# A change to a kernel

A Trainium2 kernel in raw Bass. Each change is traced through the code before it is run; then its result is given, and at the end why.

## The inputs

From the reference program:

~~~python
kernel_name = 'mk_cond_resid_d4_seqx_r4_8e9143'
~~~

The reference program's inputs, by name, type and shape:

~~~text
x: float32 [16, 256, 256]
itok_B_0_7: int32 [16]
condB_zX: float32 [16]
condB_zY: float32 [16]
condB_zR: float32 [16]
fside_BxSxS_0: float32 [16, 256, 256]
itok_B_18_1004: int32 [16]
itok_B_0_2: int32 [16]
L0_cond_weight: float32 [8, 256, 256]
L0_cond_bias: float32 [8, 256]
L2_cond_Wq: float32 [256, 256]
L2_cond_bq: float32 [256]
L2_cond_Wk: float32 [256, 256]
L2_cond_bk: float32 [256]
L2_cond_Wv: float32 [256, 256]
L2_cond_bv: float32 [256]
L2_cond_Wo: float32 [256, 256]
L2_cond_bo: float32 [256]
L2_cond_b_prev: float32 [1, 1, 256]
L2_cond_b_self: float32 [1, 1, 256]
L3_cond_wi: float32 [5, 256, 1024]
L3_cond_wo: float32 [5, 1024, 256]
L3_cond_swi: float32 [2, 256, 1024]
L3_cond_swo: float32 [2, 1024, 256]
L3_cond_g1: float32 [768, 256]
L3_cond_g2: float32 [256, 3]
~~~

## The kernel

This version passes the check below. Parts that the changes do not touch are left out, as marked.

~~~python
from contextlib import ExitStack
import numpy as np
import concourse.bass as bass
from concourse import mybir
ALU = mybir.AluOpType
ACT = mybir.ActivationFunctionType
F32 = mybir.dt.float32
F32R = mybir.dt.float32r
BF16 = mybir.dt.bfloat16
F16 = mybir.dt.float16
I32 = mybir.dt.int32
AX_X = mybir.AxisListType.X
P = 128
B = 16
S = 256
D = 256
C = D // P
H = 16
DH = D // H
SCALE = 1.0 / DH ** 0.5
HALF = H // 2
F = 1024
FC = F // P
NE = 3
CHOSEN = 2
STEPS = 4
LSTEPS = NE * STEPS
VW = 3 * DH + 1
Q_BANDS = [0, 0, 0, 1, 1, 2]
K_BANDS = [0, 1, 2, 0, 1, 0]
MASK_ROW = len(Q_BANDS) * DH
ROWS_MAX = MASK_ROW + 1
# ... lines 33 to 62 stand in the diff
ACT_FREES = ("E", "m", "q", "ks", "vs")
def family(name):
    if name in FAMILIES:
        return name, 0
    return (name[0], int(name[1:])) if name[0] in FAMILIES and name[1:].isdigit() else (None, 0)
RING = [x for x in PE_BODY if family(x)[0]]
assert len(RING) % 2 == 0 and len(RING) == sum(FAMILIES.values())
# ... lines 70 to 76 stand in the diff
FIRST, LAST = 2, B
def in_turn(i, names):
    for name in names:
        if not isinstance(i, int) or 0 <= i - lag(name) < B:
            yield name, i - lag(name)
NPROB = 3
BEHIND = 2
HI_DVE = (11, 13, 15)
LO_DVE = (1, 3, 5, 7) + HI_DVE
# ... lines 86 to 92 stand in the diff
        return
    eng.wait_ge(sem, value)
def build(nc, x, side, seq_len, subject, label, z, w0, b0, wqkvo, vecs, wi, wo, swi, swo,
          g1, g2, consts, iota, out):
    with ExitStack() as ctx:
        def sb(name, shape, dt=F32):
            return ctx.enter_context(nc.sbuf_tensor(name, shape, dt))
        def bank(name):
            return ctx.enter_context(nc.psum_tensor(name, [P, 512], F32))
        def sem(name):
            return ctx.enter_context(nc.semaphore(name))
        exp_hi = sb("exp_hi", [P, NE, 2 * C * F], F32R)
        exp_lo = sb("exp_lo", [P, NE, 2 * C * F], F32R)
        raw = sb("raw", [P, C * F])
        lin_hi = sb("lin_hi", [P, 4, C * D], F32R)
        lin_lo = sb("lin_lo", [P, 4, C * D], F32R)
        gate1 = sb("gate1", [P, NE * C, D])
        gate2 = sb("gate2", [P, C, 3])
        ident = sb("ident", [P, P])
        ident_half = sb("ident_half", [P, P], BF16)
        head_ones = sb("head_ones", [P, C * H])
        ones = sb("ones", [P, 1])
        lap_mats = sb("lap_mats", [P, C * P], F32R)
        vec = sb("vec", [P, C, NVEC])
# ... lines 117 to 129 left out
        att = sb("att", [P, C, D])
        ak_hi = sb("ak_hi", [P, C, S], F32R)
        ak_lo = sb("ak_lo", [P, C, S], F32R)
# ... lines 133 to 139 left out
        react = sb("react", [P, C, S])
# ... lines 141 to 145 left out
        x2b = sb("x2b", [P, C, S])
# ... lines 147 to 157 left out
        m_parts = sb("m_parts", [P, C, 2, 3 * HALF], BF16)
        m_rest = sb("m_rest", [P, C, HALF])
        max_rows = sb("max_rows", [3 * HALF, S], BF16)
# ... lines 161 to 179 left out
        pv = ctx.enter_context(nc.psum_tensor("pv", [P, C, 512], F32))
        pv_bank = [pv[:, t, :] for t in range(C)]
# ... lines 182 to 197 left out
        raw_in = [sem(f"raw{n}_in") for n in range(STEPS)]
# ... lines 199 to 239 left out
        att_done = sem("att_done")
        half_done = sem("half_done")
        att_turned = sem("att_turned")
        att_hi_done = sem("att_hi_done")
        att_split = sem("att_split")
        wo_done = sem("wo_done")
        shared_hi = sem("shared_hi")
        w_split = sem("w_split")
        chosen_hi = sem("chosen_hi")
        hid_filled = sem("hid_filled")
        hid_hi_done = sem("hid_hi_done")
        hid_split = sem("hid_split")
        step_done = sem("step_done")
        e_out_done = sem("e_out_done")
        gate_done = sem("gate_done")
        gate_relu = sem("gate_relu")
        logits_done = sem("logits_done")
        logits_read = sem("logits_read")
        gate_exp = sem("gate_exp")
        gate_set = sem("gate_set")
        scaled = sem("scaled")
        chosen_added = sem("chosen_added")
        mix_link = sem("mix_link")
# ... lines 263 to 268 stand in the diff
            return front_bank[RING.index(name) % 2]
        def chunked(t):
            return t[:, 0:C * S].rearrange("p (c t) -> p c t", c=C)
        def wait_filled(eng, i, name):
            kind, n = family(name)
            wait(eng, filled[kind], FAMILIES[kind], i, n + 1)
        def wait_freed(eng, i, name):
            kind, n = family(name)
            wait(eng, freed[kind], FAMILIES[kind], i, n + 1)
        def wait_prob_split(eng, i, h):
            if h in LO_DVE:
                wait(eng, prob_split_dve, N_LO_DVE[-1], i, N_LO_DVE[h])
            else:
                wait(eng, prob_split_pool, N_LO_POOL[-1], i, N_LO_POOL[h])
        def chosen_piece(n):
            size, source = C * F // STEPS, raw[:, n % STEPS * C * F // STEPS:(n % STEPS + 1) * C * F // STEPS]
            if n < STEPS:
                at = slice(n * F // STEPS, (n + 1) * F // STEPS)
                hi, lo = (part[:, CHOSEN, 0:C * F].rearrange("p (k f) -> p k f", k=C)[:, :, at] for part in (exp_hi, exp_lo))
                return hi, lo, source.rearrange("p (k f) -> p k f", k=C)
            at = slice(C * F + (n - STEPS) * size, C * F + (n - STEPS + 1) * size)
            return exp_hi[:, CHOSEN, at], exp_lo[:, CHOSEN, at], source
        def shared_piece(n):
# ... lines 292 to 299 left out
        def _(sp):
# ... lines 301 to 311 left out
            def load_wi(kind):
                for n in range(STEPS):
                    sp.dma_start(raw[:, n * C * F // STEPS:(n + 1) * C * F // STEPS].rearrange("p (k f) -> p k f", k=C),
                                 wi[bass.ds(kind, 1), :, n * F // STEPS:(n + 1) * F // STEPS].rearrange("o (k p) f -> p (o k) f", p=P)
                                 ).then_inc(raw_in[n], 16)
            def load_wo(kind, n):
                sp.dma_start(raw[:, n * C * F // STEPS:(n + 1) * C * F // STEPS].rearrange("p (f d) -> p f d", d=D),
                             wo[bass.ds(kind, 1), n * F // STEPS:(n + 1) * F // STEPS, :].rearrange("o (f p) d -> p (o f) d", p=P)
                             ).then_inc(raw_in[n], 16)
            def load_shared(n):
                e, half, (_, at) = n // 4, n % 2, shared_piece(n)
                if n % 4 < 2:
                    sp.dma_start(raw[:, at], swi[e, half * P:(half + 1) * P]).then_inc(shared_in[half], 16)
                else:
                    chunks = F // 2
                    sp.dma_start(raw[:, at].rearrange("p (f d) -> p f d", d=D),
                                 swo[e, half * chunks:(half + 1) * chunks].rearrange("(f p) d -> p f d", p=P)).then_inc(shared_in[half], 16)
# ... lines 329 to 332 left out
            def stage(name, i):
                if name == "load":
# ... lines 335 to 340 left out
                    load_x(i)
                    load_s(i)
                    load_small(i, who)
                elif name == "E15":
                    wait_filled(sp, i, name)
                elif name == "kp":
                    sp.dma_start(k_rows[MASK_ROW:MASK_ROW + 1, :, :],
                                 mask_dram[bass.ds(i, 1), :].unsqueeze(1).to_broadcast([1, H, S])).then_inc(mask_placed, 16)
                    wait(sp, q_split, 1, i, 1)
                    place(q_rows, Q_BANDS, q_parts, 0, q_placed)
                    place(q_rows, Q_BANDS, q_parts, 1, q_placed)
                    place(q_rows, Q_BANDS, q_parts, 2, q_placed)
                    wait(sp, k_part_done, 2 * C, i, 2 * C)
                    place(k_rows, K_BANDS, k_parts, 0, k_placed)
                    place(k_rows, K_BANDS, k_parts, 1, k_placed)
                elif name == "k3":
                    wait(sp, k_split, 1, i, 1)
                    place(k_rows, K_BANDS, k_parts, 2, k_placed)
                elif name in ("m0", "m1"):
                    half = int(name[1])
                    wait_freed(sp, i, name)
                    sp.dma_start(q_rows[ROWS_MAX:ROWS_EXP, half * HALF:(half + 1) * HALF, :], max_rows[:, :]).then_inc(max_placed, 16)
                elif name == "wi_load":
# ... lines 364 to 371 stand in the diff
                elif name == "sum":
                    wait(sp, mixed, 1, i, 1)
                    sp.dma_start(out[bass.ds(i, 1)].rearrange("o (c p) t -> p (o c) t", p=P), e_out[:, CHOSEN, :, :]).then_inc(stored, 16)
            sp.dma_start(subject_sb[:, :], subject).then_inc(choice_in, 16)
            load_x(0)
            sp.wait_ge(choice_in, 16)
            load_w0(chooser(subject_sb, 0, w0.shape[0]))
            load_small(0, chooser(subject_sb, 0, w0.shape[0]))
            load_s(0)
            sp.dma_start(vec[:, :, :], vecs).then_inc(consts_in, 16)
            for n in LIN_ORDER:
                sp.dma_start(raw[:, n * C * D:(n + 1) * C * D].rearrange("p (k f) -> p k f", k=C),
                             wqkvo[n].rearrange("(k p) f -> p k f", p=P)).then_inc(lin_in, 16)
            sp.dma_start(x3T[:, 0, :], consts[:, P:3 * P]).then_inc(consts_in, 16)
            sp.dma_start(ident[:, :], consts[:, 0:P]).then_inc(consts_in, 16)
            sp.dma_start(iota_sb, iota).then_inc(consts_in, 16)
            sp.dma_start(len_sb[:, :], seq_len).then_inc(consts_in, 16)
            sp.dma_start(head_ones[:, :], consts[:, 3 * P:3 * P + C * H]).then_inc(consts_in, 16)
            sp.dma_start(label_sb[:, :], label).then_inc(choice_in, 16)
            sp.wait_ge(mask_set, 1)
            sp.dma_start(mask_dram, mask_rows).then_inc(stored, 16)
            sp.wait_ge(bias_done, 1)
            sp.wait_ge(lin_split, 2)
# ... lines 395 to 397 left out
            sp.dma_start(gate1[:, :, :], g1.rearrange("(k p) f -> p k f", p=P)).then_inc(gate_in, 16)
            sp.dma_start(gate2[:, :, :], g2.rearrange("(k p) f -> p k f", p=P)).then_inc(gate_in, 16)
# ... lines 400 to 402 left out
            for i in range(FIRST):
                for name, seq in in_turn(i, SP_FIRST):
                    if name in SP_BODY:
                        stage(name, seq)
                    if seq == 0 and name in SHARED_AT[1:-1]:
                        n = SHARED_AT.index(name) + 1
                        sp.wait_ge(w_split, n - 1)
# ... lines 410 to 420 left out
            sp.wait_ge(stored, 16 * (B + 1))
        @block.tensor
        def _(pe):
            def product(acc, w_hi, w_lo, a_hi, a_lo, first, last):
                nc.tensor.matmul(acc, w_hi, a_hi, start=first, stop=False)
                nc.tensor.matmul(acc, w_hi, a_lo, start=False, stop=False)
                return nc.tensor.matmul(acc, w_lo, a_hi, start=False, stop=last)
            def linear(n):
                return (lin_hi[:, n, :].rearrange("p (k f) -> p k f", k=C),
                        lin_lo[:, n, :].rearrange("p (k f) -> p k f", k=C))
            def feature_major(psum, w, a_hi, a_lo):
                for c in range(C):
                    for k in range(C):
                        last = product(psum[:, c * S:(c + 1) * S], w[0][:, k, c * P:(c + 1) * P],
                                       w[1][:, k, c * P:(c + 1) * P], a_hi[:, k, :], a_lo[:, k, :], k == 0, k == C - 1)
                return last
            def token_major(psum, w, a_hi, a_lo):
                for t in range(C):
                    for k in range(C):
                        last = product(psum[:, t * D:(t + 1) * D], a_hi[:, k, t * P:(t + 1) * P],
                                       a_lo[:, k, t * P:(t + 1) * P], w[0][:, k, :], w[1][:, k, :], k == 0, k == C - 1)
                return last
# ... lines 443 to 450 stand in the diff
                while True:
                    u -= 2
                    if u < 0:
                        u, turn = u + len(RING), turn - 1
                    seq = turn - lag(RING[u])
                    if not isinstance(seq, int) or 0 <= seq < B:
                        wait_freed(pe, seq, RING[u])
                        break
                    if turn < 0:
                        break
                return front_psum(name)
            def attend(i, h):
                wait_prob_split(pe, i, h)
                if h == 0:
                    wait(pe, v_split, 1, i, 1)
                if h == HALF:
                    wait(pe, pv_freed, 1, i, 1)
                for t in range(C):
                    acc = pv[:, t, (h % HALF) * VW:(h % HALF + 1) * VW]
                    for k in range(C):
                        at = k * S + t * P
                        nc.tensor.matmul(acc, prob_hi[:, h % NPROB, at:at + P], v_cols[:, k, h, :], start=(k == 0), stop=False)
# ... lines 473 to 475 left out
            def front(name, i):
                if name == "pvend":
# ... lines 478 to 481 left out
                if name == "x1":
                    wait(pe, in_split, 3, i, 2)
                    last = feature_major(psum, (p_hi, p_lo), x_hi, x_lo)
                elif name == "ks":
# ... lines 486 to 489 left out
                elif name == "lap":
# ... lines 491 to 495 left out
                elif name == "vs":
                    last = token_major(psum, linear(2), s_hi, s_lo)
                elif name == "kp":
                    wait(pe, x2_split, 1, i, 1)
                    last = feature_major(psum, linear(1), x_hi, x_lo)
                elif name == "vp":
# ... lines 502 to 512 left out
                        wait(pe, k_placed, 16 * 6, i, 16 * 6)
                        wait(pe, mask_placed, 16, i, 16)
                    for t in range(C):
                        last = nc.tensor.matmul(psum[:, t * S:(t + 1) * S], q_rows[0:ROWS_MAX, h, t * P:(t + 1) * P],
                                                k_rows[0:ROWS_MAX, h, :], start=True, stop=True)
                elif name in ("m0", "m1"):
                    half = int(name[1])
                    wait(pe, max_split, 2, i, half + 1)
                    for t in range(C):
                        last = nc.tensor.transpose(psum[0:3 * HALF, :].bitcast(BF16)[:, t * P:(t + 1) * P],
                                                   m_parts[:, t, half, :], ident_half[:, :])
                elif name[0] == "E":
                    h = int(name[1:])
                    if h % HALF == 0:
                        wait(pe, max_placed, 16 * 2, i, 16 * (1 + h // HALF))
                    for k in range(C):
                        last = nc.tensor.matmul(psum[:, k * S:(k + 1) * S], k_rows[0:ROWS_EXP, h, k * P:(k + 1) * P],
                                                q_rows[0:ROWS_EXP, h, :], start=True, stop=True)
                last.then_inc(filled[family(name)[0]], 1)
                if name[0] == "E" and int(name[1:]) >= BEHIND:
                    attend(i, int(name[1:]) - BEHIND)
            def hidden(s, j):
                e = s // STEPS
# ... lines 536 to 543 stand in the diff
                    wait(pe, hid_split, LSTEPS, j, s - 1)
                psum = hid_bank[s % 2]
                for f in range(2):
                    at = (2 * (s % STEPS) + f) * P
                    for k in range(C):
                        last = product(psum[:, f * S:(f + 1) * S], hi[:, k, at:at + P], lo[:, k, at:at + P],
                                       x3_hi[:, k, :], x3_lo[:, k, :], k == 0, k == C - 1)
                last.then_inc(hid_filled, 1)
            def project(s, j):
# ... lines 553 to 558 stand in the diff
                    wait(pe, e_out_done, NE, j, e)
                for f in range(2):
                    n = 2 * (s % STEPS) + f
                    if e == CHOSEN and f == 0:
                        wait(pe, w_split, PARTS, j, SHARED + STEPS + 1 + s % STEPS)
                    for c in range(C):
                        last = product(out_bank[c][:, 0:S], hi[:, n, c * P:(c + 1) * P], lo[:, n, c * P:(c + 1) * P],
                                       hid_hi[:, s % 2, f * S:(f + 1) * S], hid_lo[:, s % 2, f * S:(f + 1) * S],
                                       n == 0, n == FC - 1)
                last.then_inc(step_done, 1)
            def rest(name, j):
# ... lines 570 to 576 stand in the diff
                elif name[0] == "H":
                    hidden(int(name[1:]), j)
                elif name[0] == "P":
                    project(int(name[1:]), j)
                elif name == "gate":
                    wait(pe, gate_terms_done, 1, j, 1)
                    for c in range(C):
                        last = nc.tensor.matmul(out_bank[c][:, S:S + 1], gate_terms[:, c * P:(c + 1) * P], ones[:, :], start=True, stop=True)
                    last.then_inc(gate_done, 1)
                elif name == "logits":
                    wait(pe, gate_relu, 1, j, 1)
                    for c in range(C):
                        last = nc.tensor.matmul(out_bank[0][:, 0:3], gate_h[:, c, :], gate2[:, c, :],
                                                start=(c == 0), stop=(c == C - 1))
                    last.then_inc(logits_done, 1)
            def bias_products():
                pe.wait_ge(lin_in, 64)
                pe.wait_ge(consts_in, 16 * 6)
                for c in range(C):
                    for k in range(C):
                        at = k * D + c * P
                        nc.tensor.matmul(pv_bank[0][:, c:c + 1], raw[:, at:at + P], vec[:, k, B_SELF:B_SELF + 1],
                                         start=(k == 0), stop=(k == C - 1))
                for c in range(C):
                    for k in range(C):
                        at = C * D + k * D + c * P
                        last = nc.tensor.matmul(pv_bank[0][:, 2 + 2 * c:4 + 2 * c], raw[:, at:at + P],
                                                vec[:, k, B_PREV:B_PREV + 2], start=(k == 0), stop=(k == C - 1))
                last.then_inc(bias_done, 1)
            def setup_before(name):
# ... lines 607 to 609 left out
                elif name == "ks":
                    pe.wait_ge(lin_split, 2)
                elif name == "lap":
                    pe.wait_ge(consts_set, 1)
                elif name == "vs":
                    pe.wait_ge(lin_split, 4)
            def stage(name, seq):
                if family(name)[0] or name == "pvend":
                    front(name, seq)
                else:
                    rest(name, seq)
# ... lines 621 to 632 left out
        def _(act):
            def front(name, i):
                if name == "x_parts":
                    wait(act, x_in, 16, i, 16)
                    nc.scalar.activation(x_hi[:, :, :], x_raw[:, :, :], ACT.Copy).then_inc(in_hi, 1)
                elif name == "w_parts":
                    wait(act, w0_in, 16, i, 16)
                    nc.scalar.activation(p_hi[:, :, :], w0_raw[:, :, :], ACT.Copy).then_inc(in_hi, 1)
                elif name == "s_parts":
                    wait(act, s_in, 16, i, 16)
                    nc.scalar.activation(s_hi[:, :, :], s_raw[:, :, :], ACT.Copy).then_inc(in_hi, 1)
                elif name == "react":
                    wait_freed(act, i, "x1")
                    nc.scalar.activation(react[:, :, :], x1T[:, :, :], ACT.Identity, bias=z_mid[:, :], scale=z_neg[:, :]
                                         ).then_inc(react_done, 1)
                elif name == "ks":
                    wait_filled(act, i, name)
                    psum = chunked(front_psum(name))
                    for c in range(C):
                        last = nc.scalar.activation(ksT[:, c, :], psum[:, c, :], ACT.Identity, bias=ebias[:, 1, c:c + 1])
                    last.then_inc(freed["ks"], 1)
                elif name == "q":
                    wait_filled(act, i, name)
                    wait(act, qk_done, 1, i - 1, 1)
                    psum = chunked(front_psum(name))
                    for c in range(C):
                        last = nc.scalar.activation(q_full[:, c, :], psum[:, c, :], ACT.Identity, bias=ebias[:, 0, c:c + 1])
                    last.then_inc(freed["q"], 1)
                elif name == "qa":
                    wait_freed(act, i, "q")
                    nc.scalar.activation(q_parts[0], q_full[:, :, :], ACT.Copy).then_inc(q_part_done, 1)
                elif name == "qb":
                    wait(act, q_rest_done, 1, i, 1)
                    nc.scalar.activation(q_parts[1], q_rest[:, :, :], ACT.Copy).then_inc(q_part_done, 1)
                elif name == "x1_parts":
                    wait_freed(act, i, "x1")
                    nc.scalar.activation(x_hi[:, :, :], x1T[:, :, :], ACT.Copy).then_inc(x1_hi, 1)
                elif name == "x2_parts":
                    wait_freed(act, i, "lap")
                    nc.scalar.activation(x_hi[:, :, :], react[:, :, :], ACT.Copy).then_inc(x2_hi, 1)
                elif name == "kp":
                    wait_filled(act, i, name)
                    psum = chunked(front_psum(name))
                    for c in range(C):
                        nc.scalar.activation(k_parts[0][:, c, :], psum[:, c, :], ACT.Identity, bias=ebias[:, 2, c:c + 1]
                                             ).then_inc(k_part_done, 1)
                elif name == "kq":
                    wait_freed(act, i, "kp")
                    for c in range(C):
                        nc.scalar.activation(k_parts[1][:, c, :], k_rest[:, c, :], ACT.Copy).then_inc(k_part_done, 1)
                elif name == "vs":
# ... lines 684 to 686 left out
                    nc.scalar.activation(v_self[:, :, :], chunked(front_psum(name)), ACT.Copy).then_inc(freed["vs"], 1)
                elif name == "vp":
                    wait_filled(act, i, name)
                    psum = chunked(front_psum(name))
# ... lines 691 to 693 left out
                elif name == "x2b":
                    wait(act, x3_done, 1, i - 1, 1)
                    for c in range(C):
                        last = nc.scalar.activation(x2b[:, c, :], react[:, c, :], ACT.Identity, bias=vec[:, c, BO:BO + 1])
                    last.then_inc(x2b_done, 1)
                elif name in ("m0", "m1"):
                    half = int(name[1])
                    heads = slice(half * HALF, (half + 1) * HALF)
                    wait_filled(act, i, name)
                    wait(act, max_placed, 16 * 2, i, 16 * half)
                    nc.scalar.activation(max_rows[:, :], front_psum(name)[0:3 * HALF, :].bitcast(BF16)[:, 0:S], ACT.Copy).then_inc(freed["m"], 1)
                    wait(act, d_self_done, 2, i, half + 1)
                    nc.scalar.activation(p_self[:, :, heads], d_self[:, :, heads], ACT.Exp, scale=SCALE).then_inc(p_self_done, 1)
                elif name[0] == "E":
# ... lines 708 to 711 left out
                    psum = front_psum(name)
                    last = nc.scalar.activation(prob[:, h % NPROB, :], psum[:, :], ACT.Exp, scale=SCALE)
                    if h not in HI_DVE:
                        if h >= NPROB:
                            wait(act, pv_done, H, i, h - NPROB + 1)
                        last = nc.scalar.activation(prob_hi[:, h % NPROB, :], psum[:, :], ACT.Exp, scale=SCALE)
                    last.then_inc(freed["E"], 1)
            def shared_hi_part(n):
                to, at = shared_piece(n)
                act.wait_ge(shared_in[n % 2], 16 * (n // 2 + 1))
                nc.scalar.activation(exp_hi[:, n // 4, to], raw[:, at], ACT.Copy).then_inc(shared_hi, 1)
            def chosen_hi_part(n, j):
                wait(act, raw_in[n % STEPS], 32, j, 16 * (1 + n // STEPS))
                hi, _, source = chosen_piece(n)
                nc.scalar.activation(hi, source, ACT.Copy).then_inc(chosen_hi, 1)
            def keep_output(e, j):
                wait(act, step_done, LSTEPS, j, (e + 1) * STEPS)
                if e == 0:
                    wait(act, stored, 16, j, 16)
                for c in range(C):
                    last = nc.scalar.activation(e_out[:, e, c, :], out_bank[c][:, 0:S], ACT.Copy)
                last.then_inc(e_out_done, 1)
# ... lines 734 to 743 stand in the diff
                    s = int(name[1:])
                    wait(act, hid_filled, LSTEPS, j, s + 1)
                    if s >= 2:
                        wait(act, step_done, LSTEPS, j, s - 1)
                    nc.scalar.activation(hid_hi[:, s % 2, :], hid_bank[s % 2][:, :], ACT.Relu).then_inc(hid_hi_done, 1)
                elif name[0] == "P" and int(name[1:]) % STEPS == STEPS - 1:
                    keep_output(int(name[1:]) // STEPS, j)
                elif name == "logits":
                    wait(act, logits_read, 1, j, 2)
                    nc.scalar.activation(gate_s[:, 4:7], gate_s[:, 1:4], ACT.Exp).then_inc(gate_exp, 1)
                elif name == "x3_parts":
                    wait(act, x3_done, 1, j, 1)
                    nc.scalar.activation(x3_hi[:, :, :], x3T[:, :, :], ACT.Copy).then_inc(x3_hi_done, 1)
                elif name == "x3_keep":
                    wait(act, x3_done, 1, j, 1)
                    wait(act, chosen_added, 1, j - 1, 1)
                    nc.scalar.activation(x3_kept[:, :, :], x3T[:, :, :], ACT.Copy).then_inc(x3_copied, 1)
                elif name == "sum":
                    wait(act, gate_set, 1, j, 1)
                    for e in (0, 1):
                        n = 9 + (e + 1) % NE
                        nc.scalar.activation(e_out[:, e, :, :], e_out[:, e, :, :], ACT.Copy, scale=gate_s[:, n:n + 1]).then_inc(scaled, 1)
            def stage(name, seq):
                if family(name)[0] or name in ("x_parts", "w_parts", "s_parts", "x1_parts", "x2_parts", "react", "qa", "qb", "kq", "x2b"):
                    front(name, seq)
                else:
                    rest(name, seq)
            for i in range(FIRST):
                for name, seq in in_turn(i, ACT_BODY):
                    if seq == 0 and name == "q":
                        act.wait_ge(consts_set, 4)
                    stage(name, seq)
                    if seq == 0 and name in SHARED_AT:
                        shared_hi_part(SHARED_AT.index(name))
            with act.Fori(FIRST, LAST) as i:
                for name, seq in in_turn(i, ACT_BODY):
                    stage(name, seq)
            for i in range(LAST, B + 2):
                for name, seq in in_turn(i, ACT_BODY):
# ... lines 783 to 789 stand in the diff
                ins.then_inc(link_sems[stretch], 1)
# ... lines 791 to 797 stand in the diff
                if name == "x_parts":
                    wait(dve, small_in, 32, i, 32)
                    nc.vector.tensor_scalar(z_neg[:, :], z_sb[:, 2:3], -1.0, None, ALU.mult)
                    linkf(nc.vector.scalar_tensor_tensor(z_mid[:, :], z_sb[:, 1:2], -2.0, z_sb[:, 2:3], ALU.mult, ALU.add))
                    linkf(nc.vector.scalar_tensor_tensor(z_mid[:, :], z_sb[:, 0:1], -2.0, z_mid[:, :], ALU.mult, ALU.add))
                    nc.vector.tensor_scalar(z_mid[:, :], z_mid[:, :], 1.0, None, ALU.add)
                elif name == "x1":
                    wait_filled(dve, i, name)
                    for c in range(C):
                        last = nc.vector.scalar_tensor_tensor(x1T[:, c, :], psum[:, c, :], b0_sb[:, c:c + 1], x_raw[:, c, :],
                                                              ALU.add, ALU.add)
                    last.then_inc(freed["x1"], 1)
                elif name == "x1_parts":
                    wait(dve, x1_hi, 1, i, 1)
                    rest_of(x1T, x_hi, x_lo).then_inc(x1_split, 1)
                elif name == "react":
                    wait(dve, react_done, 1, i, 1)
                    linkf(nc.vector.tensor_tensor(react[:, :, :], react[:, :, :], x1T[:, :, :], ALU.mult))
                    wait(dve, beside_done, 1, i, 1)
                    linkf(nc.vector.scalar_tensor_tensor(react[:, :, :], beside[:, :, :], z_sb[:, 1:2], react[:, :, :],
                                                         ALU.mult, ALU.add))
                elif name == "lap":
                    wait_filled(dve, i, name)
                    nc.vector.scalar_tensor_tensor(react[:, :, :], psum, z_sb[:, 0:1], react[:, :, :],
                                                   ALU.mult, ALU.add).then_inc(freed["lap"], 1)
                elif name == "x2_parts":
                    wait(dve, x2_hi, 1, i, 1)
                    rest_of(react, x_hi, x_lo).then_inc(x2_split, 1)
# ... lines 826 to 828 left out
                elif name == "kp":
# ... lines 830 to 833 left out
                    last.then_inc(freed["kp"], 1)
                elif name == "k3":
# ... lines 836 to 839 left out
                elif name == "vp":
# ... lines 841 to 847 left out
                    last.then_inc(freed["vp"], 1)
                elif name[0] == "S":
                    h = int(name[1:])
                    wait_filled(dve, i, name)
                    nc.vector.tensor_reduce(s_max[:, :, h:h + 1], psum, AX_X, ALU.max).then_inc(freed["S"], 1)
                    if h % HALF == HALF - 1:
                        half = h // HALF
                        heads = slice(half * HALF, (half + 1) * HALF)
                        own, top = s_self[:, :, heads], s_max[:, :, heads]
                        first, second, third = (m_parts[:, :, half, n * HALF:(n + 1) * HALF] for n in range(3))
                        wait_freed(dve, i, name)
                        nc.vector.scalar_tensor_tensor(top, top, 1.0, own, ALU.mult, ALU.max).then_inc(max_done, 1)
                        wait(dve, max_done, 2, i, half + 1)
# ... lines 861 to 865 left out
                elif name[0] == "E":
                    h = int(name[1:])
                    wait_freed(dve, i, name)
                    if h in HI_DVE:
# ... lines 870 to 873 left out
                elif name == "half":
                    wait(dve, pv_done, H, i, HALF)
                    wait(dve, p_self_done, 2, i, 1)
                    heads = slice(0, HALF)
                    for t in range(C):
                        sums = pv[:, t, 0:HALF * VW].rearrange("p (h w) -> p h w", w=VW)
                        nc.vector.tensor_reduce(att[:, t, 0:HALF * DH].rearrange("p (h d) -> p h d", d=DH),
                                                sums[:, :, 0:3 * DH].rearrange("p h (g d) -> p h d g", g=3), AX_X, ALU.add)
                    sums = pv[:, :, 0:HALF * VW].rearrange("p t (h w) -> p t h w", w=VW)
                    nc.vector.tensor_tensor(den[:, :, heads], sums[:, :, :, 3 * DH], p_self[:, :, heads], ALU.add).then_inc(pv_freed, 1)
                    wait(dve, pv_freed, 1, i, 1)
                    nc.vector.reciprocal(den[:, :, heads], den[:, :, heads]).then_inc(den_done, 1)
                elif name == "att":
                    wait(dve, pv_done, H, i, H)
                    wait(dve, p_self_done, 2, i, 2)
                    wait(dve, own_done, 1, i, 1)
                    heads = slice(HALF, H)
                    sums = pv[:, :, 0:HALF * VW].rearrange("p t (h w) -> p t h w", w=VW)
                    linkf(nc.vector.tensor_tensor(den[:, :, heads], sums[:, :, :, 3 * DH], p_self[:, :, heads], ALU.add))
                    nc.vector.reciprocal(den[:, :, heads], den[:, :, heads])
                    for t in range(C):
                        by_head = att[:, t, HALF * DH:D].rearrange("p (h d) -> p h d", d=DH)
                        linkf(nc.vector.tensor_reduce(by_head, sums[:, t, :, 0:3 * DH].rearrange("p h (g d) -> p h d g", g=3), AX_X, ALU.add))
                    for t in range(C):
                        own = v_self[:, t, HALF * DH:D]
                        linkf(nc.vector.tensor_tensor(att[:, t, HALF * DH:D], att[:, t, HALF * DH:D], own, ALU.add))
                    for t in range(C):
                        by_head = att[:, t, HALF * DH:D].rearrange("p (h d) -> p h d", d=DH)
                        last = nc.vector.tensor_tensor(by_head, by_head, den[:, t, heads].unsqueeze(2).to_broadcast([P, HALF, DH]), ALU.mult)
                    last.then_inc(att_done, 1)
            def rest(name, j):
# ... lines 905 to 914 stand in the diff
                    wait(dve, gate_set, 1, j, 1)
                    y = e_out[:, CHOSEN, :, :]
                    wait(dve, x3_copied, 1, j, 1)
                    nc.vector.scalar_tensor_tensor(y, y, gate_s[:, 9:10], x3_kept[:, :, :], ALU.mult, ALU.add).then_inc(chosen_added, 1)
                elif name == "wo":
                    wait(dve, wo_done, 1, j, 1)
                    wait(dve, x2b_done, 1, j, 1)
                    wait(dve, x3_copied, 1, j, 0)
                    nc.vector.tensor_tensor(x3T[:, :, :], chunked(pv_bank[1]), x2b[:, :, :], ALU.add).then_inc(x3_done, 1)
                elif name == "x3_parts":
                    wait(dve, x3_hi_done, 1, j, 1)
                    nc.vector.tensor_tensor(x3_lo[:, :, :], x3T[:, :, :], x3_hi[:, :, :].bitcast(F32), ALU.subtract).then_inc(x3_split, 1)
                elif name[0] == "H":
                    s = int(name[1:])
                    wait(dve, hid_hi_done, LSTEPS, j, s + 1)
                    nc.vector.scalar_tensor_tensor(hid_lo[:, s % 2, :], hid_bank[s % 2][:, :], 0.0,
                                                   hid_hi[:, s % 2, :].bitcast(F32), ALU.max, ALU.subtract).then_inc(hid_split, 1)
                elif name[:-1] == "gate":
                    e = int(name[-1])
                    wait(dve, e_out_done, NE, j, e + 1)
                    if e == 0:
                        dve.wait_ge(gate_in, 32)
                    for k in range(C):
                        w, y = gate1[:, (e + 1) % NE * C + k, :], e_out[:, e, k, 0:1]
# ... lines 939 to 945 left out
                elif name == "relu":
# ... lines 947 to 950 left out
                elif name == "logits":
# ... lines 952 to 955 left out
                elif name == "mix":
# ... lines 957 to 960 left out
            def turn(i):
                linked.update(dict.fromkeys(LINKS, 0))
                for name, seq in in_turn(i, DVE_BODY):
                    if family(name)[0] or name in ("x_parts", "x1_parts", "x2_parts", "react", "k3", "half", "att"):
                        front(name, seq)
                    else:
                        rest(name, seq)
                    if isinstance(i, int) and i == 0 and name == "x1_parts":
                        setup()
                assert all(n in (0, LINKS[stretch]) for stretch, n in linked.items()), linked
            def setup():
# ... lines 972 to 982 left out
                nc.vector.tensor_copy(ident_half[:, :], ident[:, :]).then_inc(consts_set, 1)
# ... lines 984 to 986 left out
                nc.vector.tensor_tensor(ebias[:, 0, :], pv_bank[0][:, 0:2], vec[:, :, BQ], ALU.add)
                nc.vector.tensor_tensor(ebias[:, 1, :], pv_bank[0][:, 3:6:2], vec[:, :, BK], ALU.add)
                nc.vector.tensor_tensor(ebias[:, 2, :], pv_bank[0][:, 2:6:2], vec[:, :, BK], ALU.add).then_inc(consts_set, 1)
# ... lines 990 to 997 left out
        def _(pool):
            def split_shared(n):
                to, at = shared_piece(n)
                pool.wait_ge(shared_hi, n + 1)
                nc.gpsimd.tensor_tensor(exp_lo[:, n // 4, to], raw[:, at], exp_hi[:, n // 4, to].bitcast(F32),
                                        ALU.subtract).then_inc(w_split, 1)
            def split_chosen(n, j):
                wait(pool, chosen_hi, PARTS, j, n + 1)
                hi, lo, source = chosen_piece(n)
                nc.gpsimd.tensor_tensor(lo, source, hi.bitcast(F32), ALU.subtract).then_inc(w_split, 1)
            def stage(name, i):
                first = isinstance(i, int) and i == 0
                if name[0:2] in ("wi", "wo"):
                    split_chosen(int(name[2]) + STEPS * (name[1] == "o"), i)
                elif name in ("x_parts", "w_parts", "s_parts"):
                    n = ("x_parts", "w_parts", "s_parts").index(name)
# ... lines 1014 to 1016 left out
                elif name == "x1":
                    wait_freed(pool, i, "x1")
# ... lines 1019 to 1021 left out
                elif name == "qa":
                    wait(pool, q_part_done, 2, i, 1)
                    nc.gpsimd.tensor_tensor(q_rest[:, :, :], q_full[:, :, :], q_parts[0], ALU.subtract).then_inc(q_rest_done, 1)
                elif name == "qb":
                    wait(pool, q_part_done, 2, i, 2)
                    nc.gpsimd.tensor_tensor(q_parts[2], q_rest[:, :, :], q_parts[1], ALU.subtract).then_inc(q_split, 1)
                elif name == "ks":
                    wait_freed(pool, i, "ks")
                    nc.gpsimd.tensor_tensor(ksT[:, :, :], ksT[:, :, :], q_full[:, :, :], ALU.mult).then_inc(qk_done, 1)
                elif name == "sum":
                    y = e_out[:, CHOSEN, :, :]
# ... lines 1033 to 1037 left out
                elif name == "vp":
                    wait_freed(pool, i, "vp")
# ... lines 1040 to 1043 left out
                elif name == "m1":
# ... lines 1045 to 1048 left out
                elif name == "norm":
                    cols = slice(0, HALF * DH)
                    wait(pool, den_done, 1, i, 1)
                    wait(pool, own_done, 1, i, 1)
                    nc.gpsimd.tensor_tensor(att[:, :, cols], att[:, :, cols], v_self[:, :, cols], ALU.add).then_inc(norm_link, 1)
                    wait(pool, norm_link, 1, i, 1)
                    for t in range(C):
                        by_head = att[:, t, cols].rearrange("p (h d) -> p h d", d=DH)
                        last = nc.gpsimd.tensor_tensor(by_head, by_head, den[:, t, 0:HALF].unsqueeze(2).to_broadcast([P, HALF, DH]),
# ... lines 1058 to 1080 left out
def kernel(**inputs):
# ... lines 1082 to 1085 left out
    qk_perm = np.array([(C * n + c) * DH + d for c in range(C) for d in range(DH) for n in range(HALF)])
# ... lines 1087 to 1093 left out
    lap = np.zeros((C, P, P), np.float32)
    for m in range(P):
        for c in range(C):
            for k in (C * m + c - 1, C * m + c + 1):
                k = k if 0 <= k < D else 2 * (C * m + c) - k
                lap[c, k // C, m] += 1.0
    ones = np.zeros((P, C, H), np.float32)
    for c in range(C):
        for m in range(P):
            ones[m, c, C * (m % HALF) + c] = 1.0
    consts = np.concatenate([np.eye(P, dtype=np.float32), lap[0], lap[1], ones.reshape(P, C * H)], axis=1)
# ... lines 1105 to 1107 left out
    arrays = {
# ... lines 1109 to 1113 left out
        "wi": a["L3_cond_wi"][:, feat], "wo": a["L3_cond_wo"][:, :, feat], "swi": a["L3_cond_swi"][:, feat],
# ... lines 1115 to 1122 left out
~~~

## The check

Each version is built for the chip and then run in the instruction-level simulator with its race detector on. The run must end, and the outputs must be finite and agree with the reference within bounds. A version can fail by a data race, a semaphore race, a deadlock, NaN or inf, wrong values, a read of memory that it has not written, or a refusal by the build. The simulator fills memory that was never written with NaN and refuses most reads of bytes that still belong to an earlier tile. The race detector takes semaphore waits and drains, with what follows from them, as order. Queue order serves between TensorE's matmuls and transposes, except in the row-tile case below; on another engine it does not order a compute instruction's write after an earlier compute instruction's read, whatever the distance. It also counts as data races, when nothing orders them, two engines on one PSUM bank and 32-partition quadrant, reads included; two matmuls from different row tiles of one tiling mode into one bank and quadrant; and two Pool instructions in which different Q7 cores both read or both write the same 16 partitions, the cores being counted from each operand's start partition. A wait on an engine's compute instruction covers its earlier compute instructions. Most reads of SBUF or PSUM bytes last written under another tensor's name are refused, padding included.

## Change 1, to the kernel above

~~~diff
--- before.py
+++ after.py
@@ -33,30 +33,31 @@
 ROWS_EXP = ROWS_MAX + 3
 MASKED = -1.0e30
 PE_BODY = """
-H0 S0 S1 H1 S2 S3 P0 S4 S5 H2 S6 S7 P1 H3 S8 S9 P2 m0 H4 S10 S11 P3 H5
-E0 S12 E1 P4 E2 S13 H6 E3 S14 P5 E4 S15 H7 E5 P6 E6 m1 H8 E7
-x1 P7 q E8 H9 E9 lap P8 E10 H10 E11 E12 kp E13 P9 E14 H11 E15 P10 ks pvend P11
-vs aT vp wo gate self logits
+S8 S9 P2 m0 H4 S10 S11 P3 H5 E0 S12 P4 E1 S13 H6 E2 S14 P5 E3 S15 H7 E4 P6 E5 E6 m1 H8 E7
+x1 P7 q E8 H9 E9 lap P8 E10 H10 E11 P9 E12 kp E13 H11 E14 E15 P10 ks pvend P11
+vs aT vp wo gate self H0 S0 S1 logits H1 S2 S3 P0 S4 S5 H2 S6 S7 P1 H3
 """.split()
 ACT_BODY = """
-H0 wi0 x3_keep H1 wi1 H2 wi2 wi3 H3 wo0 m0 H4 wo1 x_parts P3 H5 w_parts E0 E1 wo2 E2 H6 E3 wo3 E4 H7 E5 s_parts E6 m1 H8 E7
-x1_parts react q E8 P7 H9 E9 qa E10 x2_parts H10 E11 qb E12 kp E13 kq E14 H11 E15 ks P11
-vs aT vp x3_parts x2b logits sum
+m0 wo0 H4 wo1 x_parts P3 H5 E0 E1 w_parts H6 E2 wo2 E3 H7 wo3 E4 E5 s_parts E6 m1 H8 E7
+x1_parts react q E8 P7 H9 E9 qa E10 x2_parts H10 E11 qb E12 kp E13 kq H11 E14 E15 ks P11
+vs aT vp x3_parts x2b H0 logits wi0 H1 sum wi1 x3_keep H2 wi2 wi3 H3
 """.split()
 DVE_BODY = """
-S0 S1 H0 S2 S3 H1 S4 S5 S6 H2 S7 S8 H3 S9 x_parts S10 H4 S11 S12 H5 E1 S13 gate0 H6 S14 E3 S15 H7 E5 H8 E7
-x1 x1_parts react H9 half lap gate1 x2_parts H10 E11 kp E13 k3 H11 E15
-att aT gate2 vp wo x3_parts relu self logits mix scale
+S8 S9 S10 H4 S11 S12 H5 E1 S13 gate0 H6 S14 E3 S15 H7 x_parts E5 H8 E7
+x1 x1_parts react H9 half lap x2_parts gate1 H10 E11 kp E13 k3 H11 E15
+att aT gate2 vp wo x3_parts relu self S0 S1 logits H0 S2 mix S3 H1 scale S4 S5 S6 H2 S7 H3
 """.split()
 POOL_BODY = """
-wi0 wi1 wi2 wi3 wo0 x_parts wo1 w_parts E0 wo2 E2 wo3 E4 s_parts E6 m1 x1 E8 E9 qa E10 norm qb E12 E14 ks vp sum
+wo0 x_parts wo1 E0 w_parts E2 wo2 E4 wo3 s_parts E6 m1 x1 E8 E9 qa E10 norm qb E12 E14 ks vp wi0 wi1 sum wi2 wi3
 """.split()
 SP_BODY = """
-load wo0 wo1 wo2 wo3 m0 m1 wi_load E15 kp k3 sum
+load m0 m1 wi_load E15 kp k3 wo_load0 wo_load1 wo_load2 wo_load3 sum
 """.split()
 S_OF, E_OF = [f"S{h}" for h in range(H)], [f"E{h}" for h in range(H)]
 PRESENT = "load x_parts w_parts s_parts x1 x1_parts react q qa qb lap x2_parts ks vs kp kq k3 vp x2b self".split()
-PREVIOUS = S_OF + E_OF + "m0 m1 half norm pvend att aT wo x3_parts wi_load".split()
+PRESENT += S_OF[:HALF]
+PREVIOUS = S_OF[HALF:] + E_OF + """m0 m1 half norm pvend att aT wo x3_parts x3_keep H0 H1 H2 H3 P0 P1
+wi_load wi0 wi1 wi2 wi3 wo_load0 wo_load1 wo_load2 wo_load3""".split()
 def lag(name):
     return 0 if name in PRESENT else 1 if name in PREVIOUS else 2
 FAMILIES = {"S": H, "E": H, "m": 2, "x1": 1, "q": 1, "lap": 1, "ks": 1, "vs": 1, "kp": 1, "vp": 1, "self": 1}
@@ -70,7 +71,7 @@
 EARLY = ("x_parts", "x1", "react", "lap")
 SHARED_AT = ["ks", "vp", "E0", "E2", "E4", "E6", "m1", "E8"]
 SHARED = len(SHARED_AT)
-SP_FIRST = "load wo0 wo1 wo2 wo3 m0 E0 E2 E4 E6 m1 wi_load E15 kp k3 vp sum".split()
+SP_FIRST = "load m0 E0 E2 E4 E6 m1 wi_load E15 kp k3 vp wo_load0 wo_load1 wo_load2 wo_load3 sum".split()
 assert [x for x in SP_FIRST if x in SP_BODY] == SP_BODY
 LIN_ORDER = [0, 1, 2, 3]
 PARTS = 2 * STEPS
@@ -86,7 +87,7 @@
 N_LO_DVE = [sum(g in LO_DVE for g in range(h + 1)) for h in range(H)]
 N_LO_POOL = [h + 1 - N_LO_DVE[h] for h in range(H)]
 BQ, BK, BO, BV, B_PREV, B_SELF, NVEC = range(7)
-LINKS = {"early": 4, "attention": 4 + 5 + len(HI_DVE), "rest": 8}
+LINKS = {"early": 4, "maxima0": 2, "maxima1": 2, "attention": 5 + len(HI_DVE), "rest": 8}
 def wait(eng, sem, per_turn, turn, n):
     value = turn * per_turn + n
     if isinstance(value, int) and value <= 0:
@@ -263,6 +264,7 @@
         mixed = sem("mixed")
         stored = sem("stored")
         early_link = sem("early_link")
+        maxima_link = [sem("maxima0_link"), sem("maxima1_link")]
         attention_link = sem("attention_link")
         rest_link = sem("rest_link")
         def front_psum(name):
@@ -364,8 +366,8 @@
                     kind = chooser(label_sb, i, wi.shape[0])
                     wait(sp, w_split, PARTS, i, SHARED)
                     load_wi(kind)
-                elif name[0:2] == "wo":
-                    n = int(name[2])
+                elif name[:-1] == "wo_load":
+                    n = int(name[-1])
                     kind = chooser(label_sb, i, wo.shape[0])
                     wait(sp, w_split, PARTS, i, SHARED + n + 1)
                     load_wo(kind, n)
@@ -443,8 +445,7 @@
             def transposed(psum, src):
                 for c in range(C):
                     for t in range(C):
-                        last = nc.tensor.transpose(psum[:, c * S + t * P:c * S + (t + 1) * P],
-                                                   src[:, t, c * P:(c + 1) * P], ident[:, :])
+                        last = nc.tensor.transpose(psum[:, c, t * P:(t + 1) * P], src[:, t, c * P:(c + 1) * P], ident[:, :])
                 return last
             def open_bank(i, name):
                 u, turn = RING.index(name), i + lag(name)
@@ -536,8 +537,9 @@
                 (hi, _), (lo, _) = expert_w(exp_hi, e), expert_w(exp_lo, e)
                 if s == 0:
                     wait(pe, x3_split, 1, j, 1)
-                    pe.wait_ge(w_split, SHARED)
                     pe.wait_ge(gate_in, 32)
+                if s % STEPS == 0 and e < CHOSEN:
+                    pe.wait_ge(w_split, 4 * e + 2)
                 if e == CHOSEN:
                     wait(pe, w_split, PARTS, j, SHARED + 1 + s % STEPS)
                 if s >= 2:
@@ -553,6 +555,8 @@
                 e = s // STEPS
                 (_, hi), (_, lo) = expert_w(exp_hi, e), expert_w(exp_lo, e)
                 wait(pe, hid_split, LSTEPS, j, s + 1)
+                if s % STEPS == 0 and e < CHOSEN:
+                    pe.wait_ge(w_split, 4 * e + 4)
                 if s == 0:
                     wait(pe, logits_read, 1, j, 1)
                 elif s % STEPS == 0:
@@ -570,7 +574,7 @@
                 if name == "aT":
                     wait(pe, att_done, 1, j, 1)
                     wait(pe, half_done, 1, j, 1)
-                    transposed(pv_bank[0], att).then_inc(att_turned, 1)
+                    transposed(pv, att).then_inc(att_turned, 1)
                 elif name == "wo":
                     wait(pe, att_split, 1, j, 1)
                     feature_major(pv_bank[1], linear(3), ak_hi, ak_lo).then_inc(wo_done, 1)
@@ -734,10 +738,8 @@
             def rest(name, j):
                 if name == "aT":
                     wait(act, att_turned, 1, j, 1)
-                    psum = chunked(pv_bank[0])
-                    for c in range(C):
-                        last = nc.scalar.activation(ak_hi[:, c, :], psum[:, c, :], ACT.Identity, bias=vec[:, c, BV:BV + 1])
-                    last.then_inc(att_hi_done, 1)
+                    for c in range(C):
+                        nc.scalar.activation(ak_hi[:, c, :], pv[:, c, 0:S], ACT.Identity, bias=vec[:, c, BV:BV + 1]).then_inc(att_hi_done, 1)
                 elif name[0:2] in ("wi", "wo"):
                     chosen_hi_part(int(name[2]) + STEPS * (name[1] == "o"), j)
                 elif name[0] == "H":
@@ -783,7 +785,7 @@
                     stage(name, seq)
         @block.vector
         def _(dve):
-            link_sems = {"early": early_link, "attention": attention_link, "rest": rest_link}
+            link_sems = {"early": early_link, "maxima0": maxima_link[0], "maxima1": maxima_link[1], "attention": attention_link, "rest": rest_link}
             linked = dict.fromkeys(LINKS, 0)
             def link(ins, stretch, seq):
                 linked[stretch] += 1
@@ -791,7 +793,7 @@
                 wait(dve, link_sems[stretch], LINKS[stretch], seq, linked[stretch])
             def front(name, i):
                 def linkf(ins):
-                    link(ins, "early" if name in EARLY else "attention", i)
+                    link(ins, "early" if name in EARLY else f"maxima{int(name[1:]) // HALF}" if name[0] == "S" else "attention", i)
                 def rest_of(src, hi, lo):
                     return nc.vector.tensor_tensor(lo[:, :, :], src[:, :, :], hi[:, :, :].bitcast(F32), ALU.subtract)
                 psum = chunked(front_psum(name)) if family(name)[0] else None
@@ -905,10 +907,9 @@
                 def linke(ins):
                     link(ins, "rest", j)
                 if name == "aT":
-                    wait(dve, att_hi_done, 1, j, 1)
-                    psum = chunked(pv_bank[0])
-                    for c in range(C):
-                        last = nc.vector.scalar_tensor_tensor(ak_lo[:, c, :], psum[:, c, :], vec[:, c, BV:BV + 1],
+                    for c in range(C):
+                        wait(dve, att_hi_done, C, j, c + 1)
+                        last = nc.vector.scalar_tensor_tensor(ak_lo[:, c, :], pv[:, c, 0:S], vec[:, c, BV:BV + 1],
                                                               ak_hi[:, c, :].bitcast(F32), ALU.add, ALU.subtract)
                     last.then_inc(att_split, 1)
                 elif name == "scale":
~~~

### Trace

**1. Hunks in order.**
- Body strings rotate: S0–S7 become lag 0. H0–H3, P0, P1, x3_keep and wi0–3 become lag 1. SP's `wo0..3` become `wo_load0..3`, lag 1.
- `SP_FIRST` follows the new order.
- `LINKS` splits 4 counts off "attention" into maxima0 and maxima1, with two new semaphores.
- The SP branch is renamed.
- `transposed` writes `psum[:, c, ...]` and aT passes `pv`, so it uses two PSUM banks.
- The single `w_split` ≥ 8 wait at H0 becomes staged waits 2, 4, 6, 8.
- ACT aT increments `att_hi_done` once per c; DVE waits per c.
- `linkf` chooses the stretch by name.

**2. Names and lags.** On SP, "wo_load0"[:-1] is "wo_load", and `wi_load` is matched earlier. ACT and Pool keep "wo0", which is absent from PREVIOUS, so it has lag 2. Pool turn T runs wo0–3 of T-2, then wi0–3 of T-1. `w_split` therefore still grows per sample as wi, then wo. `wi_load` of T-1 waits 8(T-1)+8, which is wo3 of T-2, early in Pool's turn T. `wo_load n` waits for wi n of T-1. On each `raw_in[n]`, sample j's wi is followed by its wo, matching ACT's `32*j + 16` and `+32`.

**3. Link counts.** The passing constant was 4+5+3 in one stretch. att gives 1+2+2 = 5, HI_DVE gives 3, and the left-out maxima lines give the other 4, at S7 and S15. Two per half fits LINKS. Turn T runs maxima1 with seq T-1 and maxima0 with seq T. Each has its own semaphore, so `seq*2 + n` stays monotone. Turn 0 links maxima0 only, which the assert allows.

**4. Ring.** The order is S8 S9 m0 S10 S11 E0 S12 E1 S13 E2 S14 E3 S15 E4 E5 E6 m1 E7 x1 q E8 E9 lap E10 E11 E12 kp E13 E14 E15 ks vs vp self S0…S7: 42 entries, even. `open_bank` looks back two places with lags. S0 waits vp, S1 waits self; S8 wraps to S6 of turn T-1, the same sample. In turn 16, E8 skips x1 (seq 16) and finds m1 (15), of the same parity. The S family's count is monotone: S0–7 of T, then S8–15 of T in the next turn.

**5. Could S0–S7 in turn T read wrong q_rows or k_rows?** SP waits E15 of T-1, then places rows of T at kp and k3, ahead of PE's S0. S8–S15 of T read them next turn, and kp of T+1 stands behind E15 of T. The printed part of PE's S branch waits `k_placed` and `mask_placed`.

**6. Maxima buffers.** DVE S7 (T) rewrites m_parts half 0 after PE S7, which follows m0 (T-1) in TensorE order. m_rest, shared by both halves, was last read before max_split of half 1, which PE m1 waited for ahead of S7. d_self half 0 was read by ACT m0 (T-1); DVE "half" waits its `p_self_done`. s_self half 1 is read at S15 (T) before self (T+1); ACT m1 (T) waits `d_self_done`, and DVE att (T) waits its `p_self_done` ahead of self (T+1). These close.

**7. aT on two banks.** `att_done` ends DVE's reads of both pv banks. ACT copies bank 0; DVE reads bank 0 only after `2j+1` while ACT reads bank 1; DVE takes bank 1 after `2j+2`. No bank has two engines at once. wo writes bank 1 after `att_split`, which follows both readers. The next `attend` comes after PE H0's `x3_split`, hence after DVE read bank 1 for x3T. ACT's next ak_hi write waits `att_turned`, later than wo on PE.

**8. Is the weakened w_split wait enough?** `shared_piece` index n has expert n//4, and n%4 < 2 loads swi halves. H0 needs pieces 0–1 (≥2), P0 pieces 2–3 (≥4), H4 ≥6, P4 ≥8. Pool increments only after `shared_hi`, so ACT's high part is covered as well.

**9. Chosen weights moved a turn earlier.** ACT wi0–3 (T-1) overwrite exp_hi columns that H8–H11 (T-2) read in the same turn T. ACT's order is "H0 logits wi0", and ACT H0 waits `hid_filled` of PE H0, which follows H11. Pool's low part waits `chosen_hi`. wo0 (T-2) follows ACT's P11 wait on `step_done` in turn T-1. Closed.

**10. Hidden and output buffers at s = 0 and 1.** `hidden` has no hid_split wait for s < 2. P10 and P11 (T-2), earlier on PE, wait hid_split 11 and 12 of that sample, so both hid banks are read out. ACT's hid_hi write waits hid_filled of T-1, later than P11. P0 (T-1) waits logits_read T, the read of logits (T-2), agreeing with ACT's `j+2` wait. Logits follow gate_relu, and gate2 follows the third keep_output, so out_bank is clear.

**11. x3.** wo of T-1 waits `x3_copied` T-1, the keep of T-2 in the prior turn. PE wo follows H11 (T-2), so x3_hi and x3_lo may be rewritten. x3_keep (T-1) waits chosen_added (T-2) before writing x3_kept.

**12. Deadlock at the tail of a turn.** PE: gate self H0 S0 S1 logits H1 S2 S3 P0 S4 S5 H2. DVE: relu self S0 S1 logits H0 S2 mix S3 H1 scale. ACT: H0 logits wi0 H1 sum wi1 x3_keep H2. ACT logits needs DVE logits; mix needs ACT's exp, already issued; ACT H1 needs PE H1; ACT sum needs mix; x3_keep needs scale, and DVE scale needs only H1, mix and an older copy. ACT H2 needs P0, which needs DVE H0. No cycle. Pool wi1 comes after ACT sum, and SP's store comes after wo_load3, for which Pool passes sum and wi3.

**13. Deadlock at the head and middle.** P2, P3, H4 and H5 need hid_split from DVE H2 and H3 of the last turn. S11 needs ACT m0. P4 needs DVE H4 and keep_output(0), whose `stored` wait is for T-3. E5 needs S15, which DVE reaches after E3; ACT E3 needs attend 0, made after E2. ACT H7 needs P5, before E3 on PE. P9 after E11 needs DVE H9; ACT H11 needs P9 and PE H11, both before E14. E14 needs kp freed. P10 needs DVE H10. No loop appears.

**14. Start-up.** In turn 1, SP's wi_load(0) waits w_split 8, given at Pool's E8; m1's rows are already sent, so E8 can run. wo_load0(0) waits 9 from Pool wi0(0), which needs raw_in from wi_load. Turns 16 and 17 finish wi and wo of sample 15.

**15. Weighing.** The riskiest new access is ACT wi0 overwriting exp_hi in the turn of H8–H11; ACT H0's wait on `hid_filled` closes it. The left-out setup and d_self lines remain unseen. No fault was found, so a pass is forecast.

Verdict before the run: it passes the check (chance of passing: 86 in 100).

### Result

The version passed the check. It also gave the right result on a Trainium2 chip.

## Why change 1 passed

A near version deadlocked:

~~~text
DeadlockException: Deadlock detected!
simulate(): machine quiescent with 46 timeline(s) still parked — deadlock:
  core 0 I-155: parked on SemWait { wait: SyncWait { sync_type: semaphore, id: 187, ant_name: Some("w_split"), wait_mode: sem_ge_imm, wait_value: Some(3), wait_reg: None }, receive_overhead_ns: 0 }
  core 0 I-2931: parked on SemWait { wait: SyncWait { sync_type: semaphore, id: 121, ant_name: Some("E_filled"), wait_mode: sem_ge_imm, wait_value: Some(1), wait_reg: None }, receive_overhead_ns: 8 }
[cut]
~~~

From that version to this one:

~~~diff
--- before.py
+++ after.py
@@ -44,7 +44,7 @@
 """.split()
 DVE_BODY = """
-S8 H3 S9 S10 H4 S11 S12 H5 E1 S13 gate0 H6 S14 E3 S15 H7 x_parts E5 H8 E7
+S8 S9 S10 H4 S11 S12 H5 E1 S13 gate0 H6 S14 E3 S15 H7 x_parts E5 H8 E7
 x1 x1_parts react H9 half lap x2_parts gate1 H10 E11 kp E13 k3 H11 E15
-att aT gate2 vp wo x3_parts relu self S0 S1 logits H0 S2 mix S3 H1 scale S4 S5 S6 H2 S7
+att aT gate2 vp wo x3_parts relu self S0 S1 logits H0 S2 mix S3 H1 scale S4 S5 S6 H2 S7 H3
 """.split()
 POOL_BODY = """
~~~

Moving `H3` into PREVIOUS makes each engine handle it one turn after its sample enters. In turn T, PE issues `H3` of sample T-1 last, after `P1`. DVE's `H` branch waits `hid_hi_done`, which ACT raises only after `hid_filled`. DVE must therefore also hold `H3` at the end of the turn: `S4 S5 S6 H2 S7 H3`.

The near version kept it at the head, `S8 H3 S9`. In turn 0 the sample is -1 and is skipped. In turn 1 DVE waits after `S8` for a product that PE issues at the end of that turn. PE reaches S10, two ring places after S9, and `wait_freed` needs DVE's reduction of S9, which stands behind `H3`. E0 of sample 0 is never issued.

The message fits. `E_filled` ≥ 1 is likely ACT's wait at E0. `w_split` ≥ 3 is likely SP's wait for shared piece 4 at E2, since piece 2 is split only at E0. The message names no engine.

In the passing order P2, P3, H4 and H5 find `hid_split` already raised a turn earlier. The kernel before the change placed `H3` just before `S8` on PE and just after `S8` on DVE, so it did not block. The rule comes from the code: a wait in one queue must not precede work that its producer needs.

The trace in hindsight. Step 13 decided it: "P2, P3, H4 and H5 need hid_split from DVE H2 and H3 of the last turn" is the placement that the near version got wrong. Recounted: P2 waits 3, P3 waits 4, H4 waits 3, H5 waits 4, all of sample T-2. Step 4's 42 ring entries and S8's wrap to S6 also hold. Steps 3, 5, 6, 10 and 12 rested partly on left-out lines: the maxima links, part of PE's S branch, the `m_rest` and `d_self` accesses, the extra `logits_read` count and Pool's `sum`. The passing check settles those for its run.

To carry over. When an item in per-engine turn lists changes its lag, check that every consumer's list places it after the producer's position in the same turn, and that nothing the producer needs stands behind that wait.
